# A change to a kernel

A Trainium2 kernel in raw Bass. Each change is traced through the code before it is run; then its result is given, and at the end why.

## The inputs

From the reference program:

~~~python
kernel_name = 'mk_adaln_d2_jaxref_r8_f3b2fb'
~~~

The reference program's inputs, by name, type and shape:

~~~text
L0_attn_x: float32 [2, 1024, 128]
L0_attn_WQ: float32 [128, 128]
L0_attn_WK: float32 [128, 128]
L0_attn_WV: float32 [128, 128]
L0_attn_WO: float32 [128, 128]
L0_ffn_gate_w: float32 [64, 128]
L0_ffn_gate_bias: float32 [64]
L0_ffn_eg_w: float32 [64, 64, 128]
L0_ffn_eu_w: float32 [64, 64, 128]
L0_ffn_ed_w: float32 [64, 128, 64]
L0_ffn_sg_w: float32 [128, 128]
L0_ffn_su_w: float32 [128, 128]
L0_ffn_sd_w: float32 [128, 128]
L0_c: float32 [2, 128]
L0_wmod: float32 [128, 768]
L1_attn_ln0_w: float32 [128]
L1_attn_ln0_b: float32 [128]
L1_attn_ln1_w: float32 [4, 128]
L1_attn_ln1_b: float32 [4, 128]
L1_attn_ln2_w: float32 [4, 128]
L1_attn_ln2_b: float32 [4, 128]
L1_attn_time_decay: float32 [4, 128]
L1_attn_time_first: float32 [4, 128]
L1_attn_tmk: float32 [4, 128]
L1_attn_tmv: float32 [4, 128]
L1_attn_tmr: float32 [4, 128]
L1_attn_Wk: float32 [4, 128, 128]
L1_attn_Wv: float32 [4, 128, 128]
L1_attn_Wr: float32 [4, 128, 128]
L1_attn_Wo: float32 [4, 128, 128]
L1_attn_cmk: float32 [4, 128]
L1_attn_cmr: float32 [4, 128]
L1_attn_Wck: float32 [4, 512, 128]
L1_attn_Wcv: float32 [4, 128, 512]
L1_attn_Wcr: float32 [4, 128, 128]
L1_ffn_gate_w: float32 [128, 8]
L1_ffn_w1: float32 [8, 128, 64]
L1_ffn_w2: float32 [8, 64, 128]
L1_ffn_w3: float32 [8, 128, 64]
L1_c: float32 [2, 128]
L1_wmod: float32 [128, 768]
~~~

## The kernel

This version passes the check below. Parts that the changes do not touch are left out, as marked.

~~~python
import math
from contextlib import ExitStack
import concourse.bass as bass
from concourse import mybir
ALU = mybir.AluOpType
ACT = mybir.ActivationFunctionType
F32 = mybir.dt.float32
BF16 = mybir.dt.bfloat16
AX_X = mybir.AxisListType.X
P = 128
B = 2
S = 1024
# ... lines 13 to 15 left out
NC = T // CH
# ... lines 17 to 32 left out
    def sem(self, name):
        return self.nc.alloc_semaphore(name)
class LnSems:
    def __init__(self, mem):
        self.centred = mem.sem("ln_centred")
        self.squared = mem.sem("ln_squared")
        self.variance = mem.sem("ln_variance")
        self.logged = mem.sem("ln_logged")
        self.rstd = mem.sem("ln_rstd")
        self.scaled = mem.sem("ln_scaled")
def chunk(c, n=CH):
    return slice(c * n, (c + 1) * n)
# ... lines 45 to 47 left out
def ln_centre(pe, G, n, src, par=None):
    par = n % 2 if par is None else par
    if not isinstance(n, int) or n >= 2:
        pe.wait_ge(G.ln.scaled, n - 1)
    pe.matmul(G.bank[par][:, :], G.centre[:, :], src, start=True, stop=True).then_inc(G.ln.centred, 1)
def ln_variance(pe, G, n, par=None):
    par = n % 2 if par is None else par
    pe.wait_ge(G.ln.squared, n + 1)
    if not isinstance(n, int) or n >= 2:
        pe.wait_ge(G.ln.rstd, n - 1)
    pe.matmul(G.bank[2 + par][:, :], G.mean[:, :], G.sq[:, par, :], start=True, stop=True)\
        .then_inc(G.ln.variance, 1)
def ln_square(act, G, n, par=None):
    par = n % 2 if par is None else par
    act.wait_ge(G.ln.centred, n + 1)
    if not isinstance(n, int) or n >= 2:
        act.wait_ge(G.ln.variance, n - 1)
    act.activation(G.sq[:, par, :], G.bank[par][:, :], ACT.Square).then_inc(G.ln.squared, 1)
def ln_rstd(act, G, n, par=None):
    par = n % 2 if par is None else par
    act.wait_ge(G.ln.variance, n + 1)
    if not isinstance(n, int) or n >= 2:
        act.wait_ge(G.ln.scaled, n - 1)
    act.activation(G.rs[:, par, :], G.bank[2 + par][:, :], ACT.Ln, bias=G.eps[:, 0:1])\
        .then_inc(G.ln.logged, 1)
    act.wait_ge(G.ln.logged, n + 1)
    act.activation(G.rs[:, par, :], G.rs[:, par, :], ACT.Exp, scale=-0.5).then_inc(G.ln.rstd, 1)
def ln_scale(dve, G, n, dst, w, par=None):
    par = n % 2 if par is None else par
    dve.wait_ge(G.ln.rstd, n + 1)
    dve.scalar_tensor_tensor(dst, G.bank[par][:, :], w, G.rs[:, par, :], ALU.mult, ALU.mult)\
        .then_inc(G.ln.scaled, 1)
class Global:
    pass
def stage_setup(nc, G, A):
    mem = G.mem
    with ExitStack() as ctx:
# ... lines 85 to 104 left out
        with nc.Block() as block:
# ... lines 106 to 121 left out
            def _(act):
# ... lines 123 to 133 left out
                for c in range(2):
                    ln_square(act, G, c)
# ... lines 136 to 164 left out
            def _(dve):
# ... lines 166 to 169 left out
                dve.tensor_scalar(G.centre[:, :], G.ident[:, :], -1.0 / P, None, ALU.add).then_inc(centre_done, 1)
# ... lines 171 to 190 left out
                dve.tensor_scalar(G.decay[:, :], G.decay[:, :], -1.0, None, ALU.mult).then_inc(w_kept, 1)
                dve.wait_ge(mod_psum, 1)
                dve.tensor_copy(G.mod[:, :, :, :],
                                G.bank[7][:, 0:24].rearrange("p (l j b) -> p l j b", l=2, j=6)).then_inc(mod_step, 1)
                dve.wait_ge(mod_step, 1)
                gates = G.mod[:, :, 2:6:3, :]
                ones = G.mod[:, :, 1:5:3, :]
                dve.tensor_scalar(sign[:, :, :, :], gates, 0.0, 2.0, ALU.is_ge, ALU.mult).then_inc(mod_step, 1)
                for l in range(2):
                    dve.scalar_tensor_tensor(mag[:, l], gates[:, l], -1.0, gates[:, l], ALU.mult, ALU.max)\
                        .then_inc(mod_step, 1)
                dve.tensor_scalar(ones, ones, 1.0, None, ALU.add).then_inc(mod_step, 1)
# ... lines 203 to 205 left out
                for l in range(2):
                    dve.scalar_tensor_tensor(gates[:, l], sign[:, l], -1.0, mag[:, l], ALU.add, ALU.mult)\
                        .then_inc(mod_done, 1)
            @block.tensor
            def _(pe):
# ... lines 211 to 227 left out
                for c in range(2):
                    ln_centre(pe, G, c, G.x[:, chunk(c)])
                for c in range(2):
                    ln_variance(pe, G, c)
# ... lines 232 to 241 left out
def stage_qkv(nc, G):
    mem = G.mem
    with ExitStack() as ctx:
# ... lines 245 to 248 left out
        h_done = mem.sem("h_done")
# ... lines 250 to 253 left out
        sa, ca = G.mod[:, 0, 0, :], G.mod[:, 0, 1, :]
        with nc.Block() as block:
            @block.tensor
            def _(pe):
                def project(c):
                    pe.wait_ge(h_done, c + 1)
# ... lines 260 to 270 left out
                for c in range(1, NC):
                    if c + 1 < NC:
                        ln_centre(pe, G, c + 1, G.x[:, chunk(c + 1)])
                    if c >= 2:
                        ln_variance(pe, G, c)
# ... lines 276 to 278 left out
            def _(act):
# ... lines 280 to 291 left out
                for c in range(1, NC):
                    if c + 1 < NC:
                        ln_square(act, G, c + 1)
# ... lines 295 to 299 left out
            def _(dve):
# ... lines 301 to 315 left out
                for c in range(NC):
                    b = c // 2
                    ln_scale(dve, G, c, h[:, chunk(c)], ca[:, b:b + 1])
                    dve.wait_ge(G.ln.scaled, c + 1)
                    dve.tensor_scalar(h[:, chunk(c)], h[:, chunk(c)], sa[:, b:b + 1], None, ALU.add)\
                        .then_inc(h_done, 1)
# ... lines 322 to 342 left out
                    sp.wait_ge(parts_out[1][par], 48)
                sp.wait_ge(G.ones_done, 1)
                load_group(sp, G, 0)
                store(2)
                store(3)
def load_group(sp, G, g):
    heads, tokens = bass.ds(HG * (g % 4), HG), bass.ds((g // 4) * S, S)
    for r in range(3):
        sp.dma_start(G.qa[3 * DK * r:3 * DK * (r + 1), g % RING, :, :], G.rows_d[0][:, heads, tokens])\
            .then_inc(G.qk_in, 16)
    sp.dma_start(G.ka[0:ROWS, g % RING, :, :], G.rows_d[1][:, heads, tokens]).then_inc(G.qk_in, 16)
def stage_attention(nc, G):
    mem = G.mem
    SCALE = 1.0 / math.sqrt(DK)
    PIECES = [(h, i, k0, min(CH, (i + 1) * P - k0), i if k0 == 0 else 4 + i)
              for h in range(HG) for i in range(8) for k0 in range(0, (i + 1) * P, CH)]
    NP = len(PIECES)
    UNITS = [(c, j, p) for c in range(2) for j in range(4 * c + 4) for p in range(2)]
    NU = len(UNITS)
# ... lines 362 to 368 stand in the diff
    assert at == NP
    TURN = next(u for u in range(NU) if SCHED[u][0].stop == NP) + 1
    PV_C0 = 9
    DEN_C0, OUT_C0 = PV_C0 + 2, PV_C0 + 5
    PROJECT = 8
    TAIL_DEN = 2
    with ExitStack() as ctx:
        m = Memory(nc, ctx)
        qa, ka, qk_in = G.qa, G.ka, G.qk_in
        va_g = [m.sb(f"va_g{i}", [P, 8, HG, 32]) for i in range(2)]
        pt = m.sb("pt", [P, 4, 2, CH])
        part_max = m.sb("part_max", [P, HG, 12])
        top = m.sb("top", [P, HG, 8])
        neg = m.sb("neg", [P, 3, HG, 8], BF16)
        neg_rest = m.sb("neg_rest", [P, 2, HG, 8])
        neg_t = m.sb("neg_t", [3 * HG * 8, P], BF16)
        acc = m.sb("acc", [P, 2, CH])
        rden = m.sb("rden", [P, 2, CH])
        v_in = mem.sem("v_in")
# ... lines 388 to 405 left out
        with nc.Block() as block:
# ... lines 407 to 445 left out
            def _(pe):
                def pieces(g, which):
                    for n in which:
                        h, i, k0, nk, _ = PIECES[n]
                        if not isinstance(g, int) or NP * g + n >= 2:
                            pe.wait_ge(piece_max, NP * g + n - 1)
# ... lines 452 to 523 left out
                pieces(0, range(NP))
# ... lines 525 to 555 left out
            def _(dve):
                def pieces(g, which):
                    for n in which:
                        h, i, k0, nk, slot = PIECES[n]
                        dve.wait_ge(piece_psum, NP * g + n + 1)
                        dve.tensor_reduce(part_max[:, h, slot:slot + 1], max_bank[n % 2][:, 0:nk], AX_X, ALU.max)\
                            .then_inc(piece_max, 1)
                def negate(g):
                    dve.wait_ge(piece_max, NP * (g + 1))
# ... lines 565 to 567 left out
                    dve.tensor_scalar(neg[:, 0, :, :], part_max[:, :, 0:8], -1.0, None, ALU.mult).then_inc(max_step, 1)
                    dve.wait_ge(max_step, 6 * g + 2)
                    dve.scalar_tensor_tensor(neg_rest[:, 0, :, :], part_max[:, :, 0:8], -1.0, neg[:, 0, :, :],
                                             ALU.mult, ALU.subtract).then_inc(max_step, 1)
# ... lines 572 to 586 left out
                def normalise(g, c):
                    dve.wait_ge(den_inv, 2 * g + c + 1)
                    dve.tensor_tensor(G.o[:, g % 4, bass.ds((g // 4) * S + c * CH, CH)], acc[:, c, :], rden[:, c, :],
                                      ALU.mult).then_inc(out_done, 1)
# ... lines 591 to 609 left out
                pieces(0, range(NP))
# ... lines 611 to 619 left out
def add_attention(dve, G, c):
    dve.wait_ge(G.wo_psum, c + 1)
    dve.scalar_tensor_tensor(G.x[:, chunk(c)], G.bank[5 if c == 1 else 4][:, :], G.mod[:, 0, 2, c // 2:c // 2 + 1],
                             G.x[:, chunk(c)], ALU.mult, ALU.add).then_inc(G.x_new, 1)
BIG = 3e38
def stage_router(nc, G, A):
    mem = G.mem
    E, GROUPS, KEEP_GROUPS, TOP = 64, 8, 4, 6
    PER = E // GROUPS
    with ExitStack() as ctx:
# ... lines 630 to 643 left out
        x_new, h_done = G.x_new, mem.sem("h2_done")
# ... lines 645 to 648 left out
        cb, sb_ = G.mod[:, 0, 4, :], G.mod[:, 0, 3, :]
        n0 = G.ln_count
        G.ln_count += NC
        with nc.Block() as block:
            @block.tensor
            def _(pe):
                def logits(c):
                    pe.wait_ge(h_done, c + 1)
                    if c >= 1:
                        pe.wait_ge(exp_done, c)
                    for t in range(4):
                        mm = pe.matmul(G.bank[5][:, chunk(t, E)], G.h[:, chunk(4 * c + t, P)], G.gate0[:, :],
                                       start=True, stop=True)
                    mm.then_inc(logit_psum, 1)
# ... lines 663 to 669 left out
                def norm(c):
                    pe.wait_ge(x_new, c + 1)
                    ln_centre(pe, G, n0 + c, G.x[:, chunk(c)])
                    ln_variance(pe, G, n0 + c)
                norm(0)
                norm(1)
                logits(0)
                project(pe, G, 2)
                logits(1)
                for c in range(2, NC):
                    norm(c)
                    if c + 1 < NC:
                        pe.wait_ge(x_new, c + 1)
                        project(pe, G, c + 1)
                    logits(c)
# ... lines 685 to 688 left out
            def _(act):
# ... lines 690 to 699 left out
                for c in range(2):
                    ln_square(act, G, n0 + c)
                    ln_rstd(act, G, n0 + c)
                exponentials(0)
                exponentials(1)
                for c in range(2, NC):
                    ln_square(act, G, n0 + c)
                    ln_rstd(act, G, n0 + c)
# ... lines 708 to 712 left out
            def _(dve):
# ... lines 714 to 718 left out
                def route(c):
                    t4 = slice(4 * c, 4 * c + 4)
                    sc = score[:, t4, :]
                    dve.wait_ge(exp_done, c + 1)
                    link(dve.tensor_scalar(sc, sc, 1.0, None, ALU.add))
                    link(dve.reciprocal(sc, sc))
                    link(dve.tensor_tensor(sc, sc, G.gate_bias[:, :].unsqueeze(1).to_broadcast([P, 4, E]), ALU.add))
# ... lines 726 to 734 left out
                    for t in range(4 * c, 4 * c + 4):
                        last = dve.tensor_tensor(wide[:, t, 0:E].rearrange("p (g e) -> p g e", g=GROUPS),
                                                 score[:, t, :].rearrange("p (g e) -> p g e", g=GROUPS),
                                                 gmask[:, t, :].unsqueeze(2).to_broadcast([P, GROUPS, PER]), ALU.mult)
# ... lines 739 to 743 left out
                    link(dve.tensor_reduce(total[:, t4, 0], best6[:, t4, 0:TOP], AX_X, ALU.add))
                    link(dve.tensor_scalar(total[:, t4, :], total[:, t4, :], 1e-8, None, ALU.add))
# ... lines 746 to 750 left out
                    link(dve.tensor_tensor(chosen[:, t4, :], chosen[:, t4, :], wide[:, t4, 0:E], ALU.mult))
                    dve.tensor_tensor(chosen[:, t4, :], chosen[:, t4, :], total[:, t4, :].to_broadcast([P, 4, E]),
                                      ALU.mult).then_inc(comb_done, 1)
# ... lines 754 to 757 left out
                def norm(c):
                    ln_scale(dve, G, n0 + c, G.h[:, chunk(c)], cb[:, c // 2:c // 2 + 1])
                    dve.wait_ge(G.ln.scaled, n0 + c + 1)
                    dve.tensor_scalar(G.h[:, chunk(c)], G.h[:, chunk(c)], sb_[:, c // 2:c // 2 + 1], None, ALU.add)\
                        .then_inc(h_done, 1)
                norm(0)
                norm(1)
                for c in range(NC):
# ... lines 766 to 768 left out
                    if c + 2 < NC:
                        norm(c + 2)
# ... lines 771 to 787 left out
def stage_experts(nc, G, A):
    mem = G.mem
    STEPS = 33
    with ExitStack() as ctx:
# ... lines 792 to 812 left out
        with nc.Block() as block:
# ... lines 814 to 887 left out
            def _(dve):
                def step(s, k, last=False):
                    for c in range(NC):
# ... lines 891 to 893 left out
                        dve.tensor_tensor(gu[:, c % 2, :], sg[:, c % 2, :], u_bank[:, :], ALU.mult).then_inc(gu_done, 1)
# ... lines 895 to 901 left out
                        else:
                            dve.tensor_tensor(hid[:, c, :], gu[:, c % 2, :], comb[k][:, chunk(c)], ALU.mult).then_inc(hid_done, 1)
                steps(dve, step)
                for c in range(NC):
                    dve.wait_ge(y_psum, 4 * (STEPS - 1) + c + 1)
                    dve.scalar_tensor_tensor(G.x[:, chunk(c)], y_bank[c][:, :], G.mod[:, 0, 5, c // 2:c // 2 + 1],
                                             G.x[:, chunk(c)], ALU.mult, ALU.add).then_inc(G.x_l0, 1)
# ... lines 909 to 917 left out
def stage_rwkv_in(nc, G, A):
    mem = G.mem
    with ExitStack() as ctx:
        m = Memory(nc, ctx)
        h = m.sb("h_mod", [P, T])
        h_done = mem.sem("h3_done")
        n0 = G.ln_count
        G.ln_count += 2 * NC
        ca, sa = G.mod[:, 1, 1, :], G.mod[:, 1, 0, :]
        w, b = G.vec[:, 44:45], G.vec[:, 45:46]
        CALLS = [(0, 0), (0, 1), (0, 2), (1, 0), (0, 3), (1, 1), (1, 2), (1, 3)]
        with nc.Block() as block:
# ... lines 930 to 934 left out
            def _(pe):
                for n, (which, c) in enumerate(CALLS):
                    if n >= 2:
                        ln_variance(pe, G, n0 + n - 1)
                    if which == 1:
                        pe.wait_ge(h_done, c + 1)
                    ln_centre(pe, G, n0 + n, (h if which else G.x)[:, chunk(c)])
                    if n == 1:
                        ln_variance(pe, G, n0)
                ln_variance(pe, G, n0 + 7)
            @block.scalar
            def _(act):
                for n in range(len(CALLS)):
                    if n >= 2:
                        ln_rstd(act, G, n0 + n - 1)
                    ln_square(act, G, n0 + n)
                    if n == 1:
                        ln_rstd(act, G, n0)
                ln_rstd(act, G, n0 + 7)
            @block.vector
            def _(dve):
                for n, (which, c) in enumerate(CALLS):
                    bb = c // 2
                    if which == 0:
                        ln_scale(dve, G, n0 + n, h[:, chunk(c)], ca[:, bb:bb + 1])
                        dve.wait_ge(G.ln.scaled, n0 + n + 1)
                        dve.tensor_scalar(h[:, chunk(c)], h[:, chunk(c)], sa[:, bb:bb + 1], None, ALU.add).then_inc(h_done, 1)
                    else:
                        ln_scale(dve, G, n0 + n, G.r[:, chunk(c)], w)
                        dve.wait_ge(G.ln.scaled, n0 + n + 1)
                        dve.tensor_scalar(G.r[:, chunk(c)], G.r[:, chunk(c)], b, None, ALU.add).then_inc(G.r_done, 1)
def stage_rwkv(nc, G, A):
    mem = G.mem
    WK, WV, WR, WO = 0, 1, 2, 3
    WCK, WCV, WCR = 0, 4, 8
    STEPS, ACT_STEPS = 17, 8
    LAST = 2 * LAYERS - 1
    with ExitStack() as ctx:
# ... lines 973 to 1002 left out
        r_new = mem.sem("rw_r_new")
        n0 = G.ln_count
        G.ln_count += 8 * LAYERS
        banks = G.psum3
        def seq(b, q):
            return slice(b * S + q * CH, b * S + (q + 1) * CH)
        def ln_time(u, q):
            return n0 + 4 * u - 2 + q
        def ln_channel(u, q):
            return n0 + 4 * u + (2 if isinstance(u, int) and u == LAST else 4) + q
# ... lines 1013 to 1018 left out
        with nc.Block() as block:
# ... lines 1020 to 1027 left out
            def _(pe):
# ... lines 1029 to 1044 left out
                def norm(number, b, ready):
                    for q in range(2):
                        ready(q)
                        ln_centre(pe, G, number(q), G.r[:, seq(b, q)], q)
                    for q in range(2):
                        ln_variance(pe, G, number(q), q)
# ... lines 1051 to 1061 left out
                            .then_inc(r_psum, 1)
                def channel_mix(u, last):
                    def up(q, j):
                        if 4 * q + j >= 2:
                            pe.wait_ge(relu_done, 8 * u + 4 * q + j - 1)
                        pe.matmul(G.bank[4 + j % 2][:, :], wt_c[:, WCK + j, :], mix_c[:, 0, q, :], start=True, stop=True)\
                            .then_inc(f_psum, 1)
                    def down(q, j):
                        pe.wait_ge(kf_done, 8 * u + 4 * q + j + 1)
                        if q == 0 and j == 0:
                            if last:
                                pe.wait_ge(r_new, 2 * u + 2)
                            else:
                                pe.wait_ge(r_kept, u + 2)
                        mm = pe.matmul(G.bank[6 + q][:, :], wt_c[:, WCV + j, :], kf[:, j, q, :], start=(j == 0), stop=(j == 3))
                        if j == 3:
                            mm.then_inc(kv_psum, 1)
                    if not last:
                        pe.wait_ge(k_kept, 2 * u + 4)
                        pe.wait_ge(v_kept, 2 * u + 4)
# ... lines 1082 to 1088 stand in the diff
                    for j in range(4):
                        up(0, j)
                    gate(0)
                    pe.wait_ge(mixed_c, 2 * u + 2)
                    up(1, 0)
                    up(1, 1)
                    gate(1)
                    for j in range(4):
                        down(0, j)
                        if j < 2:
                            up(1, j + 2)
                    for j in range(4):
                        down(1, j)
                def body(l, b, last=False):
                    u = 2 * l + b
                    for q in range(2):
                        if not last:
                            pe.wait_ge(r_new, 2 * u + q + 1)
                            ln_centre(pe, G, ln_time(u + 1, q), G.r[:, seq(1 - b, q)], q)
                        output(u, q)
                        if not last:
                            ln_variance(pe, G, ln_time(u + 1, q), q)
                    if not last:
                        if b == 0:
                            turn_c(l, u)
# ... lines 1114 to 1119 stand in the diff
                        else:
                            pe.wait_ge(a_kept, l + 2)
                        kvr(u + 1)
                    channel_mix(u, last)
                turn_a(0)
                norm(lambda q: n0 + q, 0, lambda q: None)
                pe.wait_ge(a_kept, 1)
                kvr(0)
                layers(pe, body)
            @block.scalar
            def _(act):
                def norm(number):
                    for q in range(2):
                        ln_square(act, G, number(q), q)
                    for q in range(2):
                        ln_rstd(act, G, number(q), q)
                def keep_a(l):
                    act.wait_ge(a_turned, l + 1)
                    act.copy(wt_a[:, :, :].rearrange("p j m -> p (j m)"), G.bank[6][:, :]).then_inc(a_kept, 1)
                def keep_c(l):
# ... lines 1140 to 1174 left out
                        f = 8 * u + 4 * q + j
                        act.wait_ge(f_psum, f + 1)
                        if 4 * q + j >= 2:
                            act.wait_ge(kf_done, f - 1)
                        act.activation(rl[:, j % 2, :], G.bank[4 + j % 2][:, :], ACT.Relu).then_inc(relu_done, 1)
                def receptance(u):
                    act.wait_ge(r_kept, u + 1)
                    act.activation(sr[:, :], sr[:, :], ACT.Sigmoid).then_inc(sr_done, 1)
                def gate(u):
                    act.wait_ge(cr_psum, 2 * u + 2)
                    act.activation(sc[:, :, :], banks[:, 2:4, :], ACT.Sigmoid).then_inc(sc_done, 1)
                def body(l, b, last=False):
                    u = 2 * l + b
                    if not last:
                        for q in range(2):
                            ln_square(act, G, ln_time(u + 1, q), q)
                            ln_rstd(act, G, ln_time(u + 1, q), q)
                        if b == 0:
                            keep_c(l)
# ... lines 1194 to 1199 stand in the diff
                    gate_part(2 * u + (1 if last else 2), diff_c, vec_c, CMR, mix_c[:, 1])
                    if not last:
                        keep_r(u + 1)
                    relus(u, 0, range(2))
                    if not last:
                        decays(u + 1)
                    relus(u, 0, range(2, 4))
                    if not last:
                        weights(u + 1)
                    relus(u, 1, range(2))
                    if not last:
                        receptance(u + 1)
                    gate(u)
                    load_act_set(nc, act, EXP_LN_SET)
                    relus(u, 1, range(2, 4))
                    if not last:
                        inverse(u + 1)
                keep_a(0)
                norm(lambda q: n0 + q)
# ... lines 1219 to 1228 left out
            def _(pool):
                def gate_mix(b, call, mix):
                    for q in range(2):
                        pool.wait_ge(part_mixed, 2 * call + q + 1)
                        pool.tensor_tensor(mix[:, q, :], mix[:, q, :], hp[:, b, q * CH:(q + 1) * CH], ALU.add)\
                            .then_inc(mixed_p, 1)
                def term_2(u):
                    pool.wait_ge(wa, ACT_STEPS * u + 3)
                    pool.wait_ge(v_kept, 2 * u + 2)
                    pool.tensor_tensor(n2[:, :], e2[:, :], v_s[:, :], ALU.mult).then_inc(wp, 1)
                def squares(u, q):
                    for j in range(4):
                        pool.wait_ge(relu_done, 8 * u + 4 * q + j + 1)
                        pool.tensor_tensor(kf[:, j, q, :], rl[:, j % 2, :], rl[:, j % 2, :], ALU.mult).then_inc(kf_done, 1)
# ... lines 1243 to 1255 left out
            def _(dve):
# ... lines 1257 to 1267 left out
                def mixes(b, number, call, diff, vec, w, bias, weights, mix, mixed, between=lambda: None):
                    here = [hp[:, b, 1 + q * CH:1 + (q + 1) * CH] for q in range(2)]
                    before = [hp[:, b, q * CH:(q + 1) * CH] for q in range(2)]
                    ln_scale(dve, G, number(0), here[0], vec[:, w:w + 1], 0)
                    between()
                    ln_scale(dve, G, number(1), here[1], vec[:, w:w + 1], 1)
                    for q in range(2):
                        dve.wait_ge(G.ln.scaled, number(q) + 1)
                        dve.tensor_scalar(here[q], here[q], vec[:, bias:bias + 1], None, ALU.add).then_inc(h_step, 1)
# ... lines 1277 to 1279 left out
                    for q in range(2):
                        dve.wait_ge(h_step, 4 * call + 3 + q)
                        for i, tm in enumerate(weights):
                            last = dve.scalar_tensor_tensor(mix[:, i, q, :], diff[:, q, :], vec[:, tm:tm + 1], before[q],
                                                            ALU.mult, ALU.add)
# ... lines 1285 to 1287 left out
                def recurrence(u):
                    at = STEPS * u
# ... lines 1290 to 1292 left out
                    dve.tensor_tensor_scan(nxt, w.to_broadcast([P, S]), k_s[:, :], -1e38, ALU.add, ALU.max).then_inc(wd, 1)
                    dve.wait_ge(wd, at + 1)
                    dve.tensor_tensor(e2b[:, :], k_s[:, :], nxt, ALU.subtract).then_inc(wd, 1)
                    dve.scalar_tensor_tensor(e1b[:, :], prev, w, nxt, ALU.add, ALU.subtract).then_inc(wd, 1)
                    dve.scalar_tensor_tensor(num[:, :], k_s[:, :], first, prev, ALU.add, ALU.subtract).then_inc(wd, 1)
                    dve.wait_ge(wd, at + 4)
# ... lines 1299 to 1302 left out
                    dve.tensor_tensor(den[:, :], e2b[:, :], v_s[:, :], ALU.mult).then_inc(wd, 1)
                    dve.wait_ge(wa, ACT_STEPS * u + 2)
                    dve.tensor_tensor_scan(bb[:, 1:S + 1], e1b[:, :], e2b[:, :], 0.0, ALU.mult, ALU.add).then_inc(wd, 1)
                    dve.wait_ge(wd, at + 7)
                    dve.tensor_tensor_scan(aa[:, 1:S + 1], e1b[:, :], den[:, :], 0.0, ALU.mult, ALU.add).then_inc(wd, 1)
                    dve.wait_ge(wd, at + 9)
                    dve.wait_ge(wa, ACT_STEPS * u + 4)
                    dve.tensor_tensor(den[:, :], e1[:, :], bb[:, 0:S], ALU.mult).then_inc(wd, 1)
                    dve.tensor_tensor(num[:, :], e1[:, :], aa[:, 0:S], ALU.mult).then_inc(wd, 1)
                    dve.wait_ge(wd, at + 10)
                    for q in range(2):
                        dve.tensor_tensor(den[:, chunk(q)], den[:, chunk(q)], e2[:, chunk(q)], ALU.add).then_inc(wd, 1)
                    dve.wait_ge(wp, u + 1)
                    dve.wait_ge(wd, at + 11)
                    dve.tensor_tensor(num[:, :], num[:, :], n2[:, :], ALU.add).then_inc(wd, 1)
                    dve.wait_ge(wd, at + 14)
                    dve.wait_ge(sr_done, u + 1)
                    dve.tensor_tensor(num[:, :], num[:, :], sr[:, :], ALU.mult).then_inc(wd, 1)
                def finish(u):
                    dve.wait_ge(wd, STEPS * u + 15)
                    for q in range(2):
                        dve.wait_ge(wa, ACT_STEPS * u + 6 + 2 * q)
                        dve.tensor_tensor(rw[:, chunk(q)], num[:, chunk(q)], den[:, chunk(q)], ALU.mult).then_inc(wd, 1)
                def gated(u, b, q):
                    dve.wait_ge(sc_done, u + 1)
                    dve.wait_ge(kv_psum, 2 * u + q + 1)
                    dve.tensor_tensor(kvs[:, q, :], sc[:, q, :], G.bank[6 + q][:, :], ALU.mult).then_inc(kv_step, 1)
                    dve.wait_ge(kv_step, 2 * u + q + 1)
                    dve.tensor_tensor(G.r[:, seq(b, q)], G.r[:, seq(b, q)], kvs[:, q, :], ALU.add).then_inc(r_new, 1)
                def body(l, b, last=False):
                    u = 2 * l + b
                    def residual(q):
                        dve.wait_ge(o_psum, 2 * u + q + 1)
                        dve.tensor_tensor(G.r[:, seq(b, q)], G.r[:, seq(b, q)], G.bank[4 + q][:, :], ALU.add)\
                            .then_inc(r_mid, 1)
# ... lines 1338 to 1343 stand in the diff
                        if b == 1:
# ... lines 1345 to 1350 stand in the diff
                    if not last:
                        finish(u + 1)
                    gated(u, b, 1)
                dve.memset(hp[:, :, 0:1], 0.0).then_inc(start, 1)
                dve.memset(pp[:, 0:1], -1e38).then_inc(start, 1)
                dve.memset(aa[:, 0:1], 0.0).then_inc(r_new, 1)
                dve.memset(bb[:, 0:1], 0.0).then_inc(r_new, 1)
                dve.wait_ge(start, 2)
                dve.wait_ge(r_new, 2)
                vectors_a(0)
                time_mix(0, 0, lambda q: n0 + q, 0)
# ... lines 1362 to 1367 stand in the diff
    PAIRS = E // 2
    NN = PAIRS * NC
    with ExitStack() as ctx:
        m = Memory(nc, ctx)
        w1, w3 = m.sb("w1", [P, E, 64]), m.sb("w3", [P, E, 64])
        w2 = m.sb("w2", [P, PAIRS, P])
        logit = m.sb("logit", [P, NT, E])
        wide, wide_out = m.sb("wide2", [P, NT, 14]), m.sb("wide2_out", [P, NT, 14])
        best, pick = m.sb("best2", [P, NT, 8]), m.sb("pick2", [P, NT, 8])
        total = m.sb("total2", [P, NT, 1])
        chosen = m.sb("chosen2", [P, NT, E])
# ... lines 1379 to 1391 stand in the diff
        G.ln_count += NC
        out_d = out.rearrange("b (t p) c -> p (b t) c", p=P)
        with nc.Block() as block:
            @block.sync
            def _(sp):
                for dst, name in ((w1, "w1"), (w3, "w3")):
                    sp.dma_start(dst[:, :, :], A["L1_ffn_" + name].rearrange("e d h -> d e h")).then_inc(w_in, 16)
                sp.dma_start(w2[:, :, :], A["L1_ffn_w2"].rearrange("(p e) h d -> (e h) p d", e=2)).then_inc(w_in, 16)
                for c in range(NC):
                    sp.wait_ge(o_kept, c + 1)
                    sp.dma_start(out_d[:, 4 * c:4 * c + 4, :], o_tok[:, 4 * c:4 * c + 4, :]).then_inc(o_out, 16)
                sp.wait_ge(o_out, 16 * NC)
            @block.tensor
            def _(pe):
                def centre(c):
                    pe.wait_ge(x_new, c + 1)
                    ln_centre(pe, G, n0 + c, G.x[:, chunk(c)])
                def logits(c):
                    pe.wait_ge(h_done, c + 1)
                    for t in range(4 * c, 4 * c + 4):
                        mm = pe.matmul(G.bank[4][:, chunk(t, E)], G.h[:, chunk(t, P)], G.gate1[:, :], start=True, stop=True)
                    mm.then_inc(logit_psum, 1)
                def factors(n):
                    c, p = n // PAIRS, n % PAIRS
                    if n >= 2:
                        pe.wait_ge(cs_done, n - 1)
                    for t in range(4):
                        for e in range(2):
                            mm = pe.matmul(c_bank[n % 2][chunk(e, 64), chunk(t, P)],
                                           chosen[:, 4 * c + t, 2 * p + e:2 * p + e + 1].to_broadcast([P, 64]),
                                           G.ident[:, :], start=True, stop=True)
                    mm.then_inc(c_psum, 1)
                def down(n):
                    c, p = n // PAIRS, n % PAIRS
                    pe.wait_ge(hid_done, n + 1)
                    if p == 0 and c >= 2:
                        pe.wait_ge(x_fin, c - 1)
                    pe.matmul(y_bank[c % 2][:, :], w2[:, p, :], hid[:, n % 2, :], start=(p == 0), stop=(p == PAIRS - 1),
                              skip_group_check=True).then_inc(y_psum, 1)
                def turn(c):
                    pe.wait_ge(x_fin, c + 1)
                    if c >= 2:
                        pe.wait_ge(o_kept, c - 1)
# ... lines 1435 to 1448 stand in the diff
                factors(0)
                for n in range(NN):
                    c, p = n // PAIRS, n % PAIRS
                    if n >= 1:
                        pe.wait_ge(gs_done, n)
                    pe.matmul(g_bank, w1[:, 2 * p:2 * p + 2, :].rearrange("p e h -> p (e h)"), G.h[:, chunk(c)],
                              start=True, stop=True).then_inc(g_psum, 1)
                    if n >= 2:
                        down(n - 2)
                    if n >= 1:
                        pe.wait_ge(us_done, n)
                    pe.matmul(u_bank, w3[:, 2 * p:2 * p + 2, :].rearrange("p e h -> p (e h)"), G.h[:, chunk(c)],
                              start=True, stop=True).then_inc(u_psum, 1)
                    if n + 1 < NN:
                        factors(n + 1)
                    if p == 2 and c >= 1:
                        turn(c - 1)
                down(NN - 2)
                down(NN - 1)
# ... lines 1468 to 1480 stand in the diff
                    act.wait_ge(c_psum, n + 1)
                    if n >= 2:
                        act.wait_ge(us_done, n - 1)
                    act.copy(cs[:, n % 2, :], c_bank[n % 2]).then_inc(cs_done, 1)
                def keep_out(c):
                    act.wait_ge(o_psum, c + 1)
                    act.copy(o_tok[:, 4 * c:4 * c + 4, :], o_bank[c % 2].rearrange("p (t m) -> p t m", t=4)).then_inc(o_kept, 1)
                keep_factors(0)
                for n in range(NN):
                    c, p = n // PAIRS, n % PAIRS
                    if n + 1 < NN:
                        keep_factors(n + 1)
                    act.wait_ge(gs_done, n + 1)
                    act.activation(sg[:, n % 2, :], gs[:, n % 2, :], ACT.Silu).then_inc(silu_done, 1)
                    if p == 3 and c >= 1:
                        keep_out(c - 1)
                keep_out(NC - 1)
            @block.vector
            def _(dve):
                count = [0]
                def link(ins):
# ... lines 1502 to 1517 stand in the diff
                dve.tensor_tensor(logit[:, :, :], logit[:, :, :], total[:, :, :].to_broadcast([P, NT, E]), ALU.subtract)\
                    .then_inc(shifted, 1)
                dve.wait_ge(exp_done, 1)
                link(dve.tensor_reduce(total[:, :, 0], logit[:, :, :], AX_X, ALU.add))
                link(dve.reciprocal(total[:, :, :], total[:, :, :]))
                link(dve.tensor_tensor(wide[:, :, 0:E], logit[:, :, :], total[:, :, :].to_broadcast([P, NT, E]), ALU.mult))
                for t in range(NT):
                    last = dve.max(best[:, t, :], wide[:, t, 0:E])
                link(last)
                link(dve.tensor_copy(pick[:, :, 0:TOP], best[:, :, 0:TOP]))
                for t in range(NT):
                    last = dve.match_replace(wide_out[:, t, :], pick[:, t, :], wide[:, t, :], -BIG)
                link(last)
                link(dve.tensor_tensor(chosen[:, :, :], wide_out[:, :, 0:E], wide[:, :, 0:E], ALU.not_equal))
                dve.tensor_tensor(chosen[:, :, :], chosen[:, :, :], wide[:, :, 0:E], ALU.mult).then_inc(comb_done, 1)
                def join(n):
                    dve.wait_ge(silu_done, n + 1)
                    dve.wait_ge(us_done, n + 1)
                    if n >= 2:
                        dve.wait_ge(y_psum, n - 1)
                    dve.tensor_tensor(hid[:, n % 2, :], sg[:, n % 2, :], us[:, n % 2, :], ALU.mult).then_inc(hid_done, 1)
                def residual(c):
                    dve.wait_ge(y_psum, PAIRS * (c + 1))
                    dve.scalar_tensor_tensor(G.x[:, chunk(c)], y_bank[c % 2], gb[:, c // 2:c // 2 + 1],
                                             G.x[:, chunk(c)], ALU.mult, ALU.add).then_inc(x_fin, 1)
                for n in range(NN):
# ... lines 1544 to 1546 left out
                    dve.tensor_tensor(gs[:, n % 2, :], g_bank, cs[:, n % 2, :], ALU.mult).then_inc(gs_done, 1)
# ... lines 1548 to 1550 left out
                    dve.tensor_tensor(us[:, n % 2, :], u_bank, cs[:, n % 2, :], ALU.mult).then_inc(us_done, 1)
# ... lines 1552 to 1562 left out
def build(nc, A, out, stop=99):
    G = Global()
    with ExitStack() as ctx:
        mem = G.mem = Memory(nc, ctx)
        psum = ctx.enter_context(nc.psum_tensor("psum", [P, 8, CH], F32))
        G.bank = [psum[:, i, :] for i in range(8)]
        G.pair = [psum[:, 0:2, :], psum[:, 2:4, :]]
        G.ident = mem.sb("ident", [P, P])
        G.identb = mem.sb("identb", [P, P], BF16)
        G.mask_qk = mem.sb("mask_qk", [P, P], BF16)
        G.mask_kq = mem.sb("mask_kq", [P, P], BF16)
        G.den_row = mem.sb("den_row", [P, P])
        G.mean = mem.sb("mean", [P, P])
        G.centre = mem.sb("centre", [P, P])
        G.eps = mem.sb("eps", [P, 1])
        G.x = mem.sb("x", [P, T])
        G.vec = mem.sb("vec", [P, 46])
        G.decay = mem.sb("decay", [P, LAYERS])
        G.mod = mem.sb("mod", [P, 2, 6, B])
        G.gate0 = mem.sb("gate0", [P, 64])
        G.gate1 = mem.sb("gate1", [P, 8])
        G.gate_bias = mem.sb("gate_bias", [P, 64])
        G.wqkv = mem.sb("wqkv", [P, 3, P])
        G.wo_t = mem.sb("wo_t", [P, 4, P])
        G.sq = mem.sb("ln_sq", [P, 2, CH])
        G.rs = mem.sb("ln_rs", [P, 2, CH])
        G.ln = LnSems(mem)
        G.raw = [mem.sb(f"moe_raw{k}", [P, 3, P]) for k in range(2)]
# ... lines 1591 to 1596 stand in the diff
        G.rows_d = [nc.dram_tensor("rows_q", [3 * DK, H, T], BF16).ap(),
                    nc.dram_tensor("rows_k", [ROWS, H, T], BF16).ap()]
        with ExitStack() as attn:
            m = Memory(nc, attn)
            G.qa = m.sb("qa", [ROWS + 3, RING, HG, S], BF16)
            G.ka = m.sb("ka", [96, RING, HG, S], BF16)
            G.part = m.sb("part", [P, 2, 3, 2, CH], BF16)
            G.parts_out = [[mem.sem(f"parts_out_{n}{par}") for par in range(2)] for n in "qk"]
            G.va = m.sb("va", [P, NG, 8, HG, 32])
            G.v_pad = mem.sem("v_pad")
            G.ones_done = mem.sem("ones_done")
            G.wo_psum, G.x_new = mem.sem("wo_psum"), mem.sem("x_new")
            G.qk_in = mem.sem("qk_in")
            stage_setup(nc, G, A)
            if stop == 0:
                return dump(nc, G, out, G.x[:, :])
            G.o = m.sb("o", [P, 4, T])
            stage_qkv(nc, G)
            if stop == 1:
                return dump(nc, G, out, G.va[:, 0:2, :, :, :].rearrange("p g t h r -> p (g t h r)"))
# ... lines 1617 to 1625 left out
        G.r = mem.sb("r", [P, T])
        G.raw_a, G.raw_c = mem.sb("raw_a", [P, 4, P]), mem.sb("raw_c", [P, 9, P])
        G.a_in, G.c_in = mem.sem("rw_a_in"), mem.sem("rw_c_in")
# ... lines 1629 to 1653 left out
~~~

## The check

Each version is built for the chip and then run in the instruction-level simulator with its race detector on. The run must end, and the outputs must be finite and agree with the reference within bounds. A version can fail by a data race, a semaphore race, a deadlock, NaN or inf, wrong values, a read of memory that it has not written, or a refusal by the build. The simulator fills memory that was never written with NaN and refuses most reads of bytes that still belong to an earlier tile.

## Change 1, to the kernel above

~~~diff
--- before.py
+++ after.py
@@ -362,7 +362,7 @@
     NQ = NU // 2
     SCHED, at = [], 0
     for u in range(NU):
-        front = range(at, min(NP, at + (6 if u == 0 else 1)))
+        front = range(at, min(NP, at + (5 if u == 0 else 1)))
         back = range(front.stop, min(NP, front.stop + 1))
         SCHED.append((front, back))
         at = back.stop
@@ -1082,7 +1082,7 @@
                     def gate(q):
                         pe.wait_ge(mixed_p, 4 * u + (2 if last else 4) + q + 1)
                         if q == 0:
-                            pe.wait_ge(G.ln.rstd, ln_channel(u, 1) + 1)
+                            pe.wait_ge(G.ln.rstd, ln_channel(u, 1) + (3 if last else 1))
                         pe.matmul(G.bank[2 + q][:, :], wt_c[:, WCR, :], mix_c[:, 1, q, :], start=True, stop=True)\
                             .then_inc(cr_psum, 1)
                     pe.wait_ge(mixed_c, 2 * u + 1)
@@ -1114,6 +1114,12 @@
                         else:
                             turn_a(l + 1)
                     norm(lambda q: ln_channel(u, q), b, lambda q: pe.wait_ge(r_mid, 2 * u + q + 1))
+                    if last:
+                        for c in range(2):
+                            pe.wait_ge(G.x_l1, c + 1)
+                            ln_centre(pe, G, G.ln_count + c, G.x[:, chunk(c)])
+                        for c in range(2):
+                            ln_variance(pe, G, G.ln_count + c)
                     if not last:
                         if b == 0:
                             pe.wait_ge(c_kept, 3 * (l + 1))
@@ -1194,6 +1200,8 @@
                         else:
                             keep_a(l + 1)
                     norm(lambda q: ln_channel(u, q))
+                    if last:
+                        norm(lambda q: G.ln_count + q)
                     if not last:
                         gate_part(2 * u + 1, diff_a, vec_a, TMR, mix_a[:, 2])
                         keep_kv(u + 1)
@@ -1338,6 +1346,9 @@
                     residual(0)
                     if last:
                         residual(1)
+                        dve.wait_ge(r_new, 2 * u + 2)
+                        for c in range(2):
+                            add_rwkv(dve, G, c)
                     if b == 0:
                         vectors_c(l)
                     if not last:
@@ -1345,6 +1356,9 @@
                             vectors_a(l + 1)
                         time_mix(u + 1, 1 - b, lambda q: ln_time(u + 1, q), 2 * u + 1, lambda: residual(1))
                     mixes(b, lambda q: ln_channel(u, q), 2 * u + (1 if last else 2), diff_c, vec_c, LN2W, LN2B, (CMK,), mix_c, mixed_c)
+                    if last:
+                        for c in range(2):
+                            modulate(dve, G, G.ln_count + c, c)
                     if not last:
                         recurrence(u + 1)
                     gated(u, b, 0)
@@ -1362,6 +1376,14 @@
                 recurrence(0)
                 finish(0)
                 layers(dve, body)
+def add_rwkv(dve, G, c):
+    dve.scalar_tensor_tensor(G.x[:, chunk(c)], G.r[:, chunk(c)], G.mod[:, 1, 2, c // 2:c // 2 + 1],
+                             G.x[:, chunk(c)], ALU.mult, ALU.add).then_inc(G.x_l1, 1)
+def modulate(dve, G, n, c):
+    b = slice(c // 2, c // 2 + 1)
+    ln_scale(dve, G, n, G.h[:, chunk(c)], G.mod[:, 1, 4, b])
+    dve.wait_ge(G.ln.scaled, n + 1)
+    dve.tensor_scalar(G.h[:, chunk(c)], G.h[:, chunk(c)], G.mod[:, 1, 3, b], None, ALU.add).then_inc(G.h_l1, 1)
 def stage_last(nc, G, A, out):
     mem = G.mem
     E, TOP = 8, 2
@@ -1379,13 +1401,13 @@
         cs, gs, us, sg, hid = (m.sb(n, [P, 2, CH]) for n in ("l_cs", "l_gs", "l_us", "l_sg", "l_hid"))
         o_tok = m.sb("o_tok", [P, NT, P])
         w_in = mem.sem("l_w_in")
-        x_new, h_done = mem.sem("l_x_new"), mem.sem("l_h_done")
+        x_new, h_done = G.x_l1, G.h_l1
         logit_psum, step, shifted, exp_done = mem.sem("l_logit"), mem.sem("l_step"), mem.sem("l_shifted"), mem.sem("l_exp")
         comb_done = mem.sem("l_comb")
         c_psum, g_psum, u_psum, y_psum = mem.sem("l_c"), mem.sem("l_g"), mem.sem("l_u"), mem.sem("l_y")
         cs_done, gs_done, us_done, silu_done, hid_done = (mem.sem(n) for n in ("l_cs_d", "l_gs_d", "l_us_d", "l_silu_d", "l_hid_d"))
         x_fin, o_psum, o_kept, o_out = mem.sem("l_x_fin"), mem.sem("l_o"), mem.sem("l_o_kept"), mem.sem("l_o_out")
-        ga, cb, sb_, gb = (G.mod[:, 1, j, :] for j in (2, 4, 3, 5))
+        gb = G.mod[:, 1, 5, :]
         y_bank, o_bank = G.bank[0:2], G.bank[2:4]
         g_bank, u_bank, c_bank = G.bank[5], G.bank[6], (G.bank[4], G.bank[7])
         n0 = G.ln_count
@@ -1435,14 +1457,12 @@
                     for t in range(4):
                         mm = pe.transpose(o_bank[c % 2][:, chunk(t, P)], G.x[:, chunk(4 * c + t, P)], G.ident[:, :])
                     mm.then_inc(o_psum, 1)
-                centre(0)
-                centre(1)
-                for c in range(NC):
-                    ln_variance(pe, G, n0 + c)
-                    if c >= 1:
-                        if c + 1 < NC:
-                            centre(c + 1)
-                        logits(c - 1)
+                centre(2)
+                centre(3)
+                ln_variance(pe, G, n0 + 2)
+                ln_variance(pe, G, n0 + 3)
+                for c in range(NC - 1):
+                    logits(c)
                 logits(NC - 1)
                 pe.wait_ge(w_in, 48)
                 pe.wait_ge(comb_done, 1)
@@ -1468,13 +1488,10 @@
                 turn(NC - 1)
             @block.scalar
             def _(act):
-                ln_square(act, G, n0)
-                for c in range(NC):
-                    if c == 0:
-                        ln_square(act, G, n0 + 1)
+                for c in range(2, NC):
+                    ln_square(act, G, n0 + c)
+                for c in range(2, NC):
                     ln_rstd(act, G, n0 + c)
-                    if 1 <= c < NC - 1:
-                        ln_square(act, G, n0 + c + 1)
                 act.wait_ge(shifted, 1)
                 act.activation(logit[:, :, :], logit[:, :, :], ACT.Exp).then_inc(exp_done, 1)
                 def keep_factors(n):
@@ -1502,16 +1519,12 @@
                     count[0] += 1
                     ins.then_inc(step, 1)
                     dve.wait_ge(step, count[0])
-                for c in range(NC):
-                    dve.scalar_tensor_tensor(G.x[:, chunk(c)], G.r[:, chunk(c)], ga[:, c // 2:c // 2 + 1],
-                                             G.x[:, chunk(c)], ALU.mult, ALU.add).then_inc(x_new, 1)
+                for c in range(2, NC):
+                    add_rwkv(dve, G, c)
                 link(dve.memset(wide[:, :, E:14], BIG))
                 link(dve.memset(pick[:, :, TOP:8], BIG))
-                for c in range(NC):
-                    ln_scale(dve, G, n0 + c, G.h[:, chunk(c)], cb[:, c // 2:c // 2 + 1])
-                    dve.wait_ge(G.ln.scaled, n0 + c + 1)
-                    dve.tensor_scalar(G.h[:, chunk(c)], G.h[:, chunk(c)], sb_[:, c // 2:c // 2 + 1], None, ALU.add)\
-                        .then_inc(h_done, 1)
+                for c in range(2, NC):
+                    modulate(dve, G, n0 + c, c)
                 dve.wait_ge(logit_psum, NC)
                 link(dve.tensor_copy(logit[:, :, :], G.bank[4][:, 0:NT * E].rearrange("p (t e) -> p t e", t=NT)))
                 link(dve.tensor_reduce(total[:, :, 0], logit[:, :, :], AX_X, ALU.max))
@@ -1591,6 +1604,7 @@
         G.raw_in = [mem.sem(f"moe_raw_in{k}") for k in range(2)]
         G.h = mem.sb("h", [P, T])
         G.x_l0, G.r_done = mem.sem("x_l0"), mem.sem("r_done")
+        G.x_l1, G.h_l1 = mem.sem("x_l1"), mem.sem("h_l1")
         G.ln_count = NC
         G.comb_d = nc.dram_tensor("comb_rows", [64, T], F32).ap()
         G.psum3 = psum
~~~

### Trace

1. Hunks in diff order.
 - `SCHED`: first `front` is 5 pieces, not 6; `TURN` is derived from it.
 - `gate(q)` on PE: `G.ln.rstd` threshold +3 rather than +1 in the last body (banks 2, 3).
 - PE last body: two `ln_centre` and two `ln_variance` with numbers `G.ln_count + c` (banks 0 to 3), waiting on `G.x_l1`.
 - ACT last body: a second `norm` (`G.sq`, `G.rs`).
 - DVE last body: a wait on `r_new`, `add_rwkv` for chunks 0, 1, then `modulate` after `mixes` (`G.x`, `G.h`, `x_l1`, `h_l1`).
 - New helpers; `stage_last` keeps only chunks 2, 3 on PE, ACT and DVE; `ga`, `cb`, `sb_` removed; two semaphores move to `build`.

2. SCHED. `neg_t` has `3 * HG * 8` rows, and `HG` is 4 if that is 96. Each head then has 4 + 2·4 = 12 pieces, so `NP` = 48; `NU` = 8 + 16 = 24. Before: unit 0 takes 7 pieces, each later one 2, and `front.stop` is 6 + 2u, reaching 48 at u = 21, so `TURN` = 22. After: unit 0 takes 6, `front.stop` is 5 + 2u, 47 at u = 21 with `back` = 47..48. At u = 22 `front` = range(48, 48), stop 48, so `TURN` = 23. `assert at == NP` holds and 23 is still inside 24 units. The piece waits use absolute n (`NP * g + n - 1`), so banks `n % 2` stay guarded whatever the grouping. The lines that use `TURN` are left out; nothing printed ties it to 22.

3. Numbers in the last body. Call stage_rwkv's base n0 and N = n0 + 8·LAYERS, the advanced `G.ln_count`. With u = LAST = 2·LAYERS − 1, `ln_channel(u, q)` = n0 + 4u + 2 + q = N − 2 + q. The new calls are N and N+1, consecutive, with no gap. `stage_last` reads `n0 = G.ln_count` as the same N, then uses N+2, N+3, and advances by NC = 4. The sequence of numbers is unbroken. Parity: every printed increment (4, 8, 8·LAYERS) is even, starting from NC, so `par = n % 2` gives c, the same as the explicit q.

4. Is `G.r` final for chunks 0, 1 when `add_rwkv` reads it? `r_new` starts with 2 memset increments; `gated(u', b, q)` raises it to 2u' + 3 + q. `dve.wait_ge(r_new, 2 * u + 2)` therefore means `gated(u-1)` for both q has completed. u − 1 is sequence b = 0 of the last layer, and `seq(0, q)` is columns q·512, matching chunks 0 and 1. The last body writes only `seq(1, q)`. The preceding increments come from the same queue, so the wait is met.

5. PE side of x. `pe.wait_ge(G.x_l1, c + 1)` precedes each centring. `x_l1` is 1 then 2, both from DVE, before `mixes`. Bank 0: `ln_centre` of N waits `G.ln.scaled` ≥ N − 1, which the scale of N − 2 supplies inside `mixes`. N+1 waits for N, supplied by the scale of N − 1. Thus the banks 0 and 1 are read out before being overwritten.

6. Could this loop? DVE's first `mixes` scale waits `rstd` N − 1, which ACT's first `norm` gives once PE's channel `norm` has run; PE's channel `norm` needs only `r_mid`, incremented by `residual(0)` and `residual(1)` earlier on DVE. After that: PE centres N, N+1; ACT squares them; PE variances wait `squared` N+1, N+2 and `rstd` ≥ N − 1, N, already met; ACT's `ln_rstd` waits `scaled` N − 1 and N, given in `mixes`. DVE's `modulate` waits `rstd` N+1, N+2. ACT reaches `gate_part` only after the new `norm`, but nothing in that `norm` needs `gate_part`. Hidden waits in `mixes` (1277-1279, 1285-1287) cannot be checked; the two scales sit at its head, before them, unless the default `between` did something, and it is an empty lambda. No cycle appears in the printed lines.

7. Banks 2 and 3 against the gate matmuls. `gate(0)` writes bank 2 after `rstd` ≥ (N − 1) + 3 = N+2. That is the Exp of N+1, which follows the Ln reads of both banks through `act.wait_ge(G.ln.logged, n + 1)`. `gate(1)` on bank 3 comes later on the same queue. Had the threshold stayed at N, bank 2 could have been overwritten while still unread; the raised threshold shuts that. The Trainium skill's page on PSUM asks for guarding by bank × quadrant, and this does so.

8. Scratch. `G.sq` parity: square N waits `variance` ≥ N − 1, the matmul that read slot 0 for N − 2. `G.rs` slot 0: Ln of N waits `scaled` ≥ N − 1, the DVE reader. Both hold for N+1 by one more count. `modulate` scales N after `mixes`, and waits `scaled` N+1 before the in-place add, which the skill's VectorE page requires since its DRAIN does not make a same-engine read-after-write safe.

9. Is `G.h` free? It is a `mem.sb` tensor of `build`, distinct from the stage's `hp` and `num`. Printed rwkv lines never touch it, and the experts read it in an earlier block. First reader of the new bytes is `logits(c)`, behind `pe.wait_ge(h_done, c + 1)` with `h_done = G.h_l1`: 2 from rwkv, 4 at the end, all increments from DVE.

10. Activation tables: the added Square, Ln and Exp follow the same functions of the channel `norm`, ahead of `gate`'s Sigmoid; `load_act_set(nc, act, EXP_LN_SET)` after that Sigmoid still serves `stage_last`.

11. `stage_last`. PE: N+2 centring waits `x_new` ≥ 3 and `scaled` ≥ N+1; the DVE adds raise `x_l1` to 3 and 4. ACT squares N+2, N+3 then both `ln_rstd`; PE issues both centrings then both variances, so neither waits on a later instruction of the other. The removed waits for chunks 0, 1 moved with their instructions. `logits` 0..3 each run once, `logit_psum` reaches NC = 4. `gb` remains; no printed line of `stage_last` still names `ga`, `cb` or `sb_`. `G.x` chunks 0, 1 are updated once each.

12. Operands. `G.mod[:, 1, 4, b]` with a slice is [P, 1]; gate index 2, scale 4 and shift 3 match the removed `ga`, `cb`, `sb_`. All SBUF operands start at partition 0, with one PSUM tensor input in `ln_scale`. `x_l1` and `h_l1` are made in `build` before the stages, and the semaphore total is unchanged.

13. Weighing. The riskiest new access is the pair of variance matmuls into banks 2 and 3 just ahead of the gate matmuls; `(3 if last else 1)` closes it. The remaining doubt is the unseen use of `TURN` = 23 and the hidden lines of `mixes`. No fault follows from the printed lines, so the version is expected to pass.

Verdict before the run: it passes the check (chance of passing: 84 in 100).

### Result

The version passed the check.

## Why change 1 passed

A near version failed with a data race:

~~~text
RaceCondition: Single-core race (core 0)
READ(r) without proper synchronization with prior op WRITE(r) which is DVE instruction #1289, but this READ is only synchronized with DVE instructions through #1288.
Prior Instruction I-8321 : DVE TensorTensor wait:S[rw_kv_step]>=14 out=[dt.float32@r_set+512:[[2048, 128], [1, 512]]] in=[dt.float32@r_set+512:[[2048, 128], [1, 512]], dt.float32@kvs_set+512:[[1024, 128], [1, 512]]] op=AluOpType.add  update:S[rw_r_new]++1
[cut]
~~~

From that version to this one:

~~~diff
--- before.py
+++ after.py
@@ -1347,4 +1347,5 @@
                     if last:
                         residual(1)
+                        dve.wait_ge(r_new, 2 * u + 2)
                         for c in range(2):
                             add_rwkv(dve, G, c)
~~~

The weakest place is the new `add_rwkv` in the last body, which reads `G.r` chunks 0 and 1 soon after `gated` for the previous body wrote them on the same DVE. `dve.wait_ge(r_new, 2 * u + 2)` keeps it right.

The near version lacks only that wait. Its message names the write of `r_set+512`, after `wait:S[rw_kv_step]>=14`. Since `gated` waits for `2 * u + q + 1`, this is u = 6, q = 1, so the last u is 7. The two memsets plus 14 `gated` increments make `r_new` 16, which is 2·7 + 2. The reader is cut from the message; it is likely the chunk 1 `add_rwkv`. DVE was synchronised only through #1288, likely the `kvs` multiply.

The VectorE skill page says that its DRAIN does not make a same-engine read-after-write safe, and the message fits: on DVE a read after a write needs a wait or an explicit drain. That page also measured that one intervening DVE op removes the stale read. Two `residual` calls intervene here, so chip harm is not run and unclear.

In the earlier kernel the add stood in `stage_last`. There PE's `pe.wait_ge(r_new, 2 * u + 2)`, then `kv_psum` and the wait on it in `gated`, ordered the chunk 1 write first.

The other place to guard, gate matmuls overwriting banks 2 and 3, is covered by `(3 if last else 1)`; no run shown here tests that line alone.

The trace in hindsight. The forecast was right. Step 4 decided it: it counts `r_new` as 2u' + 3 + q, so u − 1 with q = 1 reaches 2u + 2, here 16.

Step 6 is false in "needs only `r_mid`": `ln_centre` also waits for `G.ln.scaled` at N − 3 and N − 2, which the u = 6 channel scales supply, and `ln_variance` waits for `squared` and `rstd`. No cycle follows.

Step 7's "could have been overwritten" is not shown. `gate` also waits for `mixed_p`, which Pool raises only after `part_mixed`. If ACT's `gate_part`, whose body is left out, raises `part_mixed`, it stands behind the new `norm` in ACT's queue, and that chain already orders the reads of banks 2 and 3.

Step 9's claim that the experts read `G.h` rests on left-out lines. Step 2's `NP` = 48 takes the unprinted `HG` as 4. The pass settles for the simulator the open doubts about `TURN` and the hidden lines of `mixes`.

To carry over. When a DVE read of a tensor is moved earlier, into the block whose DVE instructions write it, find the last write of those bytes and count the semaphore value that marks its completion; a place later in the same queue does not count as that wait.
